# Layer-norm inverse square root moved from a Vector-engine Newton chain to a GpSimd power instruction

A Trainium2 kernel in raw Bass, reviewed for correctness before it was run.

## The reference

~~~python
import numpy as np
import jax
import jax.numpy as jnp
def _softmax(x, axis=-1):
    return jax.nn.softmax(x, axis=axis)
def _gelu(x):
    return jax.nn.gelu(x, approximate=True)
def _silu(x):
    return jax.nn.silu(x)
def _sigmoid(x):
    return jax.nn.sigmoid(x)
def _layernorm(x, axis=-1, eps=1e-05):
    m = jnp.mean(x, axis=axis, keepdims=True)
    v = jnp.var(x, axis=axis, keepdims=True)
    return (x - m) / jnp.sqrt(v + eps)
def _scatter_add(tgt, idx, src, axis=0):
    return tgt.at[idx].add(src)
def _segment_sum(src, seg, n):
    return jax.ops.segment_sum(src, seg, n)
kernel_name = 'mk_gnn_preln_d1_gnn_r64_b75b6d'
def setup_inputs(seed: int=0):
    np.random.seed(seed)
    _w = jnp.asarray
    def _rec_inputs():
        import jax
        import jax.numpy as jnp
        _gk = jax.random.key(seed)
        x = -0.000202 + 1 * jax.random.normal(jax.random.fold_in(_gk, 1), (100000, 128), jnp.float32)
        src = jax.random.randint(jax.random.fold_in(_gk, 2), (50000,), 0, 100000, jnp.int32)
        dst = jax.random.randint(jax.random.fold_in(_gk, 3), (50000,), 0, 100000, jnp.int32)
        _o = jnp.argsort(dst, stable=True)
        src = src[_o]
        dst = dst[_o]
        edge_type_4 = jax.random.randint(jax.random.fold_in(_gk, 12), (50000,), 0, 4, jnp.int32)
        return (x, src, dst, edge_type_4)
    x, src, dst, edge_type_4 = _rec_inputs()
    def _L0_gnn_setup():
        import jax, jax.numpy as jnp
        import numpy as np
        N_NODES = 50000
        N_EDGES = 10000
        HIDDEN = 128
        EDGE_TYPES = 4
        key = jax.random.key(seed)
        ks = jax.random.split(key, 12)
        H, T = (HIDDEN, EDGE_TYPES)
        s1 = 1.0 / np.sqrt(2 * H)
        s2 = 1.0 / np.sqrt(H)
        return {'x': jax.random.normal(ks[0], (N_NODES, H), dtype=jnp.float32), 'edge_index': jax.random.randint(ks[1], (2, N_EDGES), 0, N_NODES, dtype=jnp.int64), 'edge_type': jax.random.randint(ks[2], (N_EDGES,), 0, T, dtype=jnp.int64), 'W1': jax.random.uniform(ks[3], (T, 2 * H, H), jnp.float32, -s1, s1), 'b1': jax.random.uniform(ks[4], (T, H), jnp.float32, -s1, s1), 'W2': jax.random.uniform(ks[5], (T, H, H), jnp.float32, -s2, s2), 'b2': jax.random.uniform(ks[6], (T, H), jnp.float32, -s2, s2), 'W_ih': jax.random.uniform(ks[7], (3 * H, H), jnp.float32, -s2, s2), 'W_hh': jax.random.uniform(ks[8], (3 * H, H), jnp.float32, -s2, s2), 'b_ih': jax.random.uniform(ks[9], (3 * H,), jnp.float32, -s2, s2), 'b_hh': jax.random.uniform(ks[10], (3 * H,), jnp.float32, -s2, s2)}
    _L0_gnn_all = _L0_gnn_setup()
    _L0_gnn_in = {k: v for k, v in _L0_gnn_all.items() if k in ('W1', 'b1', 'W2', 'b2', 'W_ih', 'W_hh', 'b_ih', 'b_hh')}
    del _L0_gnn_all
    return {'x': x, 'src': src, 'dst': dst, 'edge_type_4': edge_type_4, 'L0_gnn_W1': _L0_gnn_in['W1'], 'L0_gnn_b1': _L0_gnn_in['b1'], 'L0_gnn_W2': _L0_gnn_in['W2'], 'L0_gnn_b2': _L0_gnn_in['b2'], 'L0_gnn_W_ih': _L0_gnn_in['W_ih'], 'L0_gnn_W_hh': _L0_gnn_in['W_hh'], 'L0_gnn_b_ih': _L0_gnn_in['b_ih'], 'L0_gnn_b_hh': _L0_gnn_in['b_hh']}
def reference(x, src, dst, edge_type_4, L0_gnn_W1, L0_gnn_b1, L0_gnn_W2, L0_gnn_b2, L0_gnn_W_ih, L0_gnn_W_hh, L0_gnn_b_ih, L0_gnn_b_hh):
    import jax
    import jax.numpy as jnp
    def _L0_gnn_ref(x, edge_index, edge_type, W1, b1, W2, b2, W_ih, W_hh, b_ih, b_hh):
        import jax, jax.numpy as jnp
        import numpy as np
        N_NODES = 50000
        N_EDGES = 10000
        HIDDEN = 128
        EDGE_TYPES = 4
        num_nodes = x.shape[0]
        src, dst = (edge_index[0], edge_index[1])
        msg_input = jnp.concatenate([x[src], x[dst]], axis=1)
        n_types = W1.shape[0]
        msgs = jnp.zeros((msg_input.shape[0], x.shape[1]), dtype=x.dtype)
        for t in range(n_types):
            h = jax.nn.relu(msg_input @ W1[t] + b1[t])
            m = h @ W2[t] + b2[t]
            msgs = msgs + jnp.where((edge_type == t)[:, None], m, jnp.zeros((), x.dtype))
        agg = jax.ops.segment_sum(msgs, dst, num_segments=num_nodes)
        gi = agg @ W_ih.T + b_ih
        gh = x @ W_hh.T + b_hh
        i_r, i_z, i_n = jnp.split(gi, 3, axis=1)
        h_r, h_z, h_n = jnp.split(gh, 3, axis=1)
        r = jax.nn.sigmoid(i_r + h_r)
        z = jax.nn.sigmoid(i_z + h_z)
        n = jnp.tanh(i_n + r * h_n)
        return (1.0 - z) * n + z * x
    edge_index = jnp.stack([src, dst])
    h = jnp.maximum(_layernorm(x, axis=-1), 0.0)
    x = x + _L0_gnn_ref(h, edge_index, edge_type_4, L0_gnn_W1, L0_gnn_b1, L0_gnn_W2, L0_gnn_b2, L0_gnn_W_ih, L0_gnn_W_hh, L0_gnn_b_ih, L0_gnn_b_hh)
    return x
_drawn_inputs = setup_inputs
def setup_inputs(seed=0):
    import zlib
    import numpy as np
    out = dict(_drawn_inputs(seed))
    spreads = {}
    factors = {'L0_gnn_b1': 27.024, 'L0_gnn_b2': 6.062, 'L0_gnn_b_hh': 4.909, 'L0_gnn_b_ih': 2.683}
    for name, (base, spread) in spreads.items():
        noise = np.random.default_rng([zlib.crc32(name.encode()), seed]).standard_normal(out[name].shape)
        drawn = base * np.exp(spread * noise) if base else spread * noise
        out[name] = jnp.asarray(drawn.astype(out[name].dtype))
    for name, factor in factors.items():
        out[name] = (out[name] * factor).astype(out[name].dtype)
    return out
~~~

## The kernel before

This version passed the check below.

Parts that the change does not touch are left out, as marked.

~~~python
from contextlib import ExitStack
import concourse.bass as bass
from concourse import mybir
F32 = mybir.dt.float32
F32R = mybir.dt.float32r
I32 = mybir.dt.int32
ALU = mybir.AluOpType
ACT = mybir.ActivationFunctionType
AX_X = mybir.AxisListType.X
P = 128
D = 128
TYPES = 4
TILES = 4
GROUP = TILES * P
HALF = GROUP // 2
WIN = 64
EPS = 1e-5
RSQRT_SEED = 0x5F3759DF
CAP_TILES = 102
CAP = CAP_TILES * P
UNITS = 2 * CAP_TILES
PITCH = 272
ROW = 2 * D + 1
TAG = 2 * D
UNROLL = 8
HEAD = 32
LAG = 20
AHEAD = 7
MARGIN = 10
LEAD = 9
LN_COLS = 32
LN_LINKS = 16
def groups_of(rows):
    return -(-rows // GROUP)
def due(value):
    return not isinstance(value, int) or value > 0
def within(g, count):
    return not isinstance(g, int) or 0 <= g < count
def uses(g, slot, ring, inc):
    return (g - slot) * (inc // ring) + inc
def pipeline(nc, eng, last, loop_end, step):
    for i in range(0, HEAD):
        step(i, i % UNROLL)
    with nc.Fori(HEAD, loop_end - UNROLL + 1, UNROLL, engines=[eng.engine], hint_back_edge=True) as i:
        for j in range(UNROLL):
            step(i + j, j)
    for i in range(loop_end, last + 1):
        step(i, i % UNROLL)
def gnn_layer(nc, x, edge_rows, dst_cols, dst_flat, types, W1, b1, W2, b2, WihT, WhhT, b_ih, b_hh, out):
    NODES = x.shape[0]
    NG = groups_of(NODES)
    EG = edge_rows.shape[1]
    ECOLS = EG * TILES
    EROWS = ECOLS * P
    SCATTERS = ECOLS // 2
    BOUNDS = 2 * NG
    BP = BOUNDS // 4
    LAST = NG - 1 + LAG + 2
    LOOP_END = (SCATTERS - LEAD) // UNROLL * UNROLL
    CHECKED = (ECOLS - 1 - TILES - MARGIN) // TILES + 1
    JUNK = TYPES * CAP
    lists = nc.dram_tensor("lists", (JUNK + EROWS, 2), I32, kind="Internal").ap()
    DENSE = TYPES * CAP
    MROWS = DENSE + NG * GROUP
    messages = nc.dram_tensor("messages", (MROWS, PITCH), F32, kind="Internal").ap()
    node_sums = nc.dram_tensor("node_sums", (NG * GROUP + P, D), F32, kind="Internal").ap()
    starts_dram = nc.dram_tensor("starts", (P * 16,), I32, kind="Internal").ap()
    ctx = ExitStack()
    with ctx:
        def sb(name, shape, dt=F32):
            return ctx.enter_context(nc.sbuf_tensor(name, shape, dt))
        def sem(name):
            return ctx.enter_context(nc.semaphore(name))
        iota_i = sb("iota_i", [P, HALF], I32)
        iota = sb("iota", [P, HALF])
        part_i = sb("part_i", [P, 1], I32)
        part = sb("part", [P, 1])
        ident = sb("ident", [P, P])
        base_i = sb("base_i", [P, 2 * NG], I32)
        base = sb("base", [P, 2 * NG])
        ones128 = sb("ones128", [P, P])
# ... lines 82 to 101 left out
        row_is = sb("row_is", [2, 2])
        records = sb("records", [P, ECOLS, 3], I32)
        dst_i = sb("dst_i", [P, ECOLS], I32)
        dst_f = sb("dst_f", [P, ECOLS])
        is_type = sb("is_type", [P, TYPES, ECOLS], F32R)
        before = sb("before", [P, TYPES, ECOLS + 1])
        stage = sb("stage", [P, UNROLL, 2, 3], I32)
        rows_now = sb("rows_now", [P, UNROLL, 2, 2], I32)
        bound_i = sb("bound_i", [P, 4], I32)
        bound = sb("bound", [P, 4])
        rank = sb("rank", [P, 4])
        rank_i = sb("rank_i", [P, 4], I32)
        base_count = sb("base_count", [P, 4, TYPES])
        count = sb("count", [P, 4, TYPES])
        starts_f = sb("starts_f", [P, 4, TYPES])
        starts_i = sb("starts_i", [P, 16], I32)
        starts_two = sb("starts_two", [BP, 2, 16], I32)
        starts = sb("starts_row", [1, 4 * BOUNDS], I32)
        limit_i = sb("limit_i", [P, 16], I32)
        limit = sb("limit", [P, 16])
        odd = sb("odd", [P, 6])
        odd_some = sb("odd_some", [P, 16])
        odd_sum = sb("odd_sum", [P, 1])
        general = sb("general", [1, 1], I32)
        needed_i = sb("needed_i", [P, CHECKED], I32)
        needed = sb("needed", [P, CHECKED])
        short = sb("short", [P, CHECKED])
        short_all = sb("short_all", [P, CHECKED])
        e_x = sb("e_x", [P, UNROLL, 4, D])
        e_h = sb("e_h", [P, 2, 4, D])
        e_ht = sb("e_ht", [P, 2, GROUP])
        e_r = sb("e_r", [P, 2, 2 * P])
        e_msg = sb("e_msg", [P, UNROLL, 2, 260], F32R)
        bn = sb("bn", [P, LN_COLS, 6])
        means = sb("means", [P, LN_COLS])
        squares = sb("squares", [P, LN_COLS])
        diff = sb("diff", [P, LN_COLS])
        quarter = sb("quarter", [P, LN_COLS])
        var = sb("var", [P, LN_COLS])
        root = sb("root", [P, LN_COLS])
        root2 = sb("root2", [P, LN_COLS])
        root_t = sb("root_t", [P, LN_COLS])
        root_u = sb("root_u", [P, LN_COLS])
        rstd = sb("rstd", [P, 2, LN_COLS])
        shift = sb("shift", [P, 2, LN_COLS])
        n_x = sb("n_x", [P, UNROLL, GROUP])
        n_h = sb("n_h", [P, 2, GROUP])
        n_xh = sb("n_xh", [P, 4, GROUP])
        n_win = sb("n_win", [P, 4, 4, 260], F32R)
        n_rel = sb("n_rel", [P, 2, 4])
        n_sel = sb("n_sel", [P, 2, 4, HALF], F32R)
        n_h_hi = sb("n_h_hi", [P, 2, GROUP], F32R)
        n_h_lo = sb("n_h_lo", [P, 2, GROUP], F32R)
        n_a_hi = sb("n_a_hi", [P, 2, GROUP], F32R)
        n_a_lo = sb("n_a_lo", [P, 2, GROUP], F32R)
        n_r = sb("n_r", [P, 2, GROUP])
        n_t = sb("n_t", [P, 2, GROUP])
        n_n = sb("n_n", [P, 2, GROUP])
# ... lines 160 to 163 left out
        def borrow(buffer, at, width):
            return buffer.rearrange("p r w -> p (r w)")[:, at:at + width]
        type_rows = borrow(n_t[:], 0, GROUP).bitcast(I32).rearrange("p (k c) -> p k c", k=TILES)
        type_rows_f = borrow(n_t[:], GROUP, GROUP).rearrange("p (k c) -> p k c", k=TILES)
        edge_cols = borrow(n_n[:], 0, 2 * ECOLS).bitcast(I32).rearrange("p (g k) -> p g k", k=2 * TILES)
        place, listed = (borrow(n_d[:], at, ECOLS) for at in (0, ECOLS))
        spot, spots = (borrow(n_e[:], at, ECOLS) for at in (0, ECOLS))
        ones_cols = borrow(n_zc[:], 0, ECOLS)
        junk_i = borrow(n_zc[:], ECOLS, ECOLS).bitcast(I32)
        type_cols = borrow(n_r[:], 0, ECOLS)
        last_f = borrow(n_xh[:], 0, ECOLS)
        last_i = borrow(n_xh[:], ECOLS + TYPES * CAP * 2 // P, ECOLS).bitcast(I32)
        zeros = borrow(n_xh[:], ECOLS, TYPES * CAP * 2 // P).bitcast(I32)
        passed = borrow(n_out[:], 0, 4 * ECOLS).rearrange("p (b c) -> p b c", b=4)
        passed_n = borrow(n_x[:], 0, 4 * ECOLS).rearrange("p (b c) -> p b c", b=4)
        found = n_t[:].rearrange("p r w -> p (r w)").bitcast(I32).rearrange("p (k b c) -> p k b c", k=2, b=4)
        found_f = n_n[:].rearrange("p r w -> p (r w)").rearrange("p (k b c) -> p k b c", k=2, b=4)
        smaller = borrow(n_zc[:], 0, 4 * P).rearrange("p (b c) -> p b c", b=4)
        mine = borrow(n_zc[:], 4 * P, 4 * P).rearrange("p (b c) -> p b c", b=4)
        pairs = borrow(n_r[:], 0, 2 * ECOLS).bitcast(I32).rearrange("p (k c) -> p k c", k=2)
        descends = borrow(n_zc[:], 0, ECOLS)
        g_x = borrow(n_d[:], 0, 2 * D).rearrange("p (k d) -> p k d", k=2)
        g_h = borrow(n_d[:], 2 * D, 2 * D).rearrange("p (k d) -> p k d", k=2)
        g_ht = borrow(n_d[:], 4 * D, 2 * D)
        g_r = borrow(n_e[:], 0, 4 * D).rearrange("p (k d) -> p k d", k=4)
        g_msg = borrow(n_e[:], 4 * D, D)
        g_spread = borrow(n_e[:], 5 * D, D)
        g_same = borrow(n_e[:], 6 * D, D)
        g_sum = borrow(n_e[:], 7 * D, D)
        g_row_out = borrow(n_xh[:], 0, 260)
        g_row_in = borrow(n_r[:], 0, D)
        g_zero = borrow(n_r[:], D, D)
        gate_word = sb("gate_word", [1, 2])
        g_idx = sb("g_idx", [P, 3], I32)
        g_types = sb("g_types", [P, TYPES])
        g_dst = sb("g_dst", [P, 1])
        g_bn = sb("g_bn", [P, 2, 6])
        g_mv = sb("g_mv", [P, 2, 2])
        g_var = sb("g_var", [P, 2])
        g_power = sb("g_power", [P, 2])
        g_rstd = sb("g_rstd", [P, 2])
        g_shift = sb("g_shift", [P, 2])
        g_tag = sb("g_tag", [P, 1])
        bank = [ctx.enter_context(nc.psum_tensor(f"bank{b}", [P, GROUP], F32)) for b in range(8)]
        BT, BA, BRZ, BHN, BIN, BE0, BE1 = (0, 1), 2, 3, 4, 5, 6, 7
        hidden_part = slice(0, 2 * P)
        message_part = slice(2 * P, 4 * P)
        s_edges = sem("s_edges")
        s_dst = sem("s_dst")
        s_types = sem("s_types")
        s_weights = sem("s_weights")
        s_last = sem("s_last")
        s_pairs = sem("s_pairs")
        s_iota = sem("s_iota")
        s_split = sem("s_split")
# ... lines 219 to 244 left out
        g_vared = sem("g_vared")
        g_rooted = sem("g_rooted")
        g_normed = sem("g_normed")
        g_turned = sem("g_turned")
# ... lines 249 to 255 left out
        g_added = sem("g_added")
        g_fetched = sem("g_fetched")
        g_summed = sem("g_summed")
        g_scattered = sem("g_scattered")
        g_loaded = sem("g_loaded")
        g_split = sem("g_split")
        g_stored = sem("g_stored")
        g_starts = sem("g_starts")
        l_staged = sem("l_staged")
        l_gated = sem("l_gated")
        l_scattered = [sem(f"l_scattered{s}") for s in range(UNROLL)]
        l_loaded = [sem(f"l_loaded{s}") for s in range(UNROLL)]
        e_gathered = [sem(f"e_gathered{s}") for s in range(UNROLL)]
        e_stored = [sem(f"e_stored{s}") for s in range(UNROLL)]
        ln_ops = sem("ln_ops")
        n_stats = sem("n_stats")
        e_tagged = sem("e_tagged")
        e_normed = sem("e_normed")
        e_turned = sem("e_turned")
        e_evaced = sem("e_evaced")
        e_hid = sem("e_hid")
        e_relued = sem("e_relued")
        e_messaged = sem("e_messaged")
        e_high = sem("e_high")
        e_low = sem("e_low")
        n_loaded = [sem(f"n_loaded{s}") for s in range(UNROLL)]
        n_windowed = [sem(f"n_windowed{s}") for s in range(4)]
        n_stored = [sem(f"n_stored{s}") for s in range(4)]
        n_normed = sem("n_normed")
        n_turned = sem("n_turned")
        n_xhed = sem("n_xhed")
# ... lines 287 to 306 left out
        N_WEIGHTS = 8
        N_SPLITS = 3
        NODE_TILES = NG * TILES
        LN_LAST = max(UNITS, NG - 1 + LAG - 8)
        LN_END = LN_LAST
        GENERAL_STEP = 14
        block = ctx.enter_context(nc.Block())
        TAIL = NODES - (NG - 1) * GROUP
        parts = [(k, min(P, TAIL - k * P)) for k in range(TILES) if TAIL > k * P]
        def unit_rows(table, q, pair_):
            two = table[2 * pair_ * CAP:2 * (pair_ + 1) * CAP, :].rearrange("(t c) w -> c t w", t=2)
            return two[bass.ds((q - pair_) * (P // 2), P), :, :]
        def scatters_before(i):
            return min(i + LEAD, LEAD - 2 + 2 * i)
        @block.sync
        def _(sp):
# ... lines 323 to 340 left out
            def load_rows(q, m):
                s = m % UNROLL
                sp.dma_start(rows_now[:, s], unit_rows(lists, q, m % 2)).then_inc(l_loaded[s], 16)
            def wait_scatters(first, last):
                for u in range(first, last):
                    sp.wait_ge(l_scattered[u % UNROLL], uses(u, u % UNROLL, UNROLL, 32))
# ... lines 347 to 379 left out
            def step(i, m):
# ... lines 381 to 394 left out
                if within(g, NG):
# ... lines 396 to 407 left out
                    for half in range(2):
                        for t in range(TYPES):
                            at = t % 2 * WIN
                            if half == 1 and t == 3 and within(g + LAG - 6, UNITS):
                                sp.wait_ge(e_tagged, g + LAG - 6)
                            sp.dma_start(n_win[at:at + WIN, s, 2 * half + t // 2, 0:ROW].bitcast(F32),
                                         messages[bass.ds(firsts[4 * half + t], WIN), 0:ROW]
# ... lines 415 to 421 left out
        def _(pool):
            G = nc.gpsimd
# ... lines 424 to 430 left out
            G.iota(needed_i[:], pattern=[[P, CHECKED]], base=P, channel_multiplier=0)
            G.memset(g_power[:], -0.5).then_inc(s_iota, 1)
            def stage_records(u, m):
                s = m % UNROLL
                if isinstance(u, int) and u >= UNROLL:
                    for k in range(4):
                        pool.wait_ge(l_scattered[s + k], uses(u - 8 + k, s + k, UNROLL, 32))
                G.tensor_copy(stage[:, s:s + 4, :, :].rearrange("p u k c -> p (u k) c"),
                              records[:, bass.ds(2 * u, 8), :]).then_inc(l_staged, 4)
# ... lines 440 to 451 left out
            def transfers_may_start(turn):
                pool.wait_ge(l_gated, turn)
                G.tensor_tensor(gate_word[:, 0:1], g_power[0:1, 0:1], g_power[0:1, 0:1], ALU.add).then_inc(l_gated, 1)
            def general_sums():
                pool.wait_ge(s_general, 1)
                with pool.If(pool.value_load(general[:], min_val=0, max_val=1) > 0):
                    pool.wait_ge(g_cleared, 16 * (NODE_TILES + 1))
                    G.tensor_tensor(gate_word[:, 1:2], g_power[0:1, 0:1], g_power[0:1, 0:1], ALU.add).then_inc(g_gated, 1)
                    with pool.Fori(0, ECOLS) as c:
                        pool.wait_ge(g_indexed, c + 1)
                        pool.wait_ge(g_gated, 3 * c + 1)
                        G.tensor_tensor(gate_word[:, 1:2], g_power[0:1, 0:1], g_power[0:1, 0:1], ALU.add).then_inc(g_gated, 1)
                        for end in range(2):
                            G.indirect_dma_start(g_x[:, end, :], None, x,
                                                 bass.IndirectOffsetOnAxis(ap=g_idx[:, end:end + 1], axis=0)
                                                 ).then_inc(g_xed, 16)
                        G.indirect_dma_start(g_sum, None, node_sums,
                                             bass.IndirectOffsetOnAxis(ap=g_idx[:, 2:3], axis=0)).then_inc(g_fetched, 16)
                        pool.wait_ge(g_vared, c + 1)
                        G.tensor_tensor(g_rstd[:], g_var[:], g_power[:], ALU.pow).then_inc(g_rooted, 1)
                        pool.wait_ge(g_summed, c + 1)
                        pool.wait_ge(g_gated, 3 * c + 2)
                        G.tensor_tensor(gate_word[:, 1:2], g_power[0:1, 0:1], g_power[0:1, 0:1], ALU.add).then_inc(g_gated, 1)
                        G.indirect_dma_start(node_sums, bass.IndirectOffsetOnAxis(ap=g_idx[:, 2:3], axis=0),
                                             g_sum, None).then_inc(g_scattered, 16)
                        pool.wait_ge(g_scattered, 16 * c + 16)
                        pool.wait_ge(g_gated, 3 * c + 3)
                        G.tensor_tensor(gate_word[:, 1:2], g_power[0:1, 0:1], g_power[0:1, 0:1], ALU.add).then_inc(g_gated, 1)
            pool.wait_ge(s_cleared, 16)
            pool.wait_ge(s_spots, 1)
            for u in (0, 4):
                stage_records(u, u)
            for u in range(scatters_before(0)):
                if u % 4 == 0:
                    pool.wait_ge(l_staged, u + 4)
                scatter(u, u)
            stage_records(8, 8)
            pool.wait_ge(s_iota, 1)
            G.tensor_tensor(gate_word[:, 0:1], g_power[0:1, 0:1], g_power[0:1, 0:1], ALU.add).then_inc(l_gated, 1)
            def units_of(i, m):
                if not isinstance(i, int):
                    return [(i + LEAD, m + LEAD)]
                return [(u, u) for u in range(scatters_before(i), min(scatters_before(i + 1), SCATTERS))]
            def step(i, m):
                units = units_of(i, m)
                if within(i, UNITS):
                    pool.wait_ge(l_loaded[m % UNROLL], uses(i, m % UNROLL, UNROLL, 16))
                    if due(i - 7):
                        pool.wait_ge(e_normed, i - 7)
                for u, k in units:
                    if k % 4 == 0:
                        pool.wait_ge(l_staged, u + 4)
                transfers_may_start(i + 1)
                for u, k in units:
                    scatter(u, k)
                if within(i, UNITS):
                    gather(i, m)
                for u, k in units_of(i + 1, m + 1):
                    if k % 4 == 0 and due(u - 7):
                        stage_records(u, k)
                if isinstance(i, int) and i == 3:
                    pool.wait_ge(s_rank_i, 1)
                    for b in range(4):
                        for k, table in enumerate((dst_flat[0:EROWS], types[0, :])):
                            G.indirect_dma_start(found[:, k, b, :], None, table.rearrange("(c p) -> c p", p=P),
                                                 bass.IndirectOffsetOnAxis(ap=rank_i[:, b:b + 1], axis=0)
                                                 ).then_inc(s_found, 16)
                if isinstance(i, int) and i == GENERAL_STEP:
                    general_sums()
            pipeline(nc, pool, LAST, LOOP_END, step)
        @block.vector
        def _(dve):
            V = nc.vector
            chain = [0]
            def link(ins):
                chain[0] += 1
                ins.then_inc(s_prep, 1)
                dve.wait_ge(s_prep, chain[0])
            def find_spots():
# ... lines 531 to 552 left out
                for t in range(TYPES):
                    if t:
                        dve.wait_ge(s_masks, t)
                    link(V.tensor_scalar(place, type_cols, float(t), None, ALU.is_equal))
                    V.scalar_tensor_tensor(out=is_type[:, t, :], in0=dst_f[:], scalar=float(NODES), in1=place,
                                           op0=ALU.is_lt, op1=ALU.mult).then_inc(s_masks, 1)
                for t in range(TYPES):
                    dve.wait_ge(s_ranked, t + 1)
# ... lines 561 to 574 left out
            def prepare_weights():
# ... lines 576 to 583 left out
                V.scalar_tensor_tensor(out=b2_rows[:], in0=b2_lo[:].bitcast(F32), scalar=row_is[:, 1:2],
                                       in1=b2_parts[:], op0=ALU.mult, op1=ALU.add).then_inc(s_edges_ready, 1)
                link(V.tensor_tensor(bsum[:], bih[:], bhh[:], ALU.add))
                V.tensor_scalar(bneg[:], bsum[:], -1.0, None, ALU.mult).then_inc(s_gates_ready, 1)
                V.tensor_scalar(base[:], base_i[:], -1.0, None, ALU.mult).then_inc(s_bases, 1)
            def rank_bounds():
                V.tensor_copy(bound[:], bound_i[:])
# ... lines 591 to 595 left out
                link(V.tensor_reduce(rank[:], passed, AX_X, ALU.add))
                V.tensor_scalar(rank_i[:], rank[:], float(ECOLS - 1), None, ALU.min).then_inc(s_rank_i, 1)
                for t in range(TYPES):
                    link(V.tensor_tensor(passed_n, passed,
# ... lines 600 to 647 left out
            def general_sums():
                dve.wait_ge(s_general, 1)
                with dve.If(dve.value_load(general[:], min_val=0, max_val=1) > 0):
                    V.memset(g_zero, 0.0).then_inc(g_blank, 1)
                    with dve.Fori(0, ECOLS) as c:
# ... lines 653 to 661 left out
                        dve.wait_ge(g_ops, 5 * c + 1)
                        V.tensor_scalar(g_spread, ones128[:], g_dst[:], None, ALU.mult).then_inc(g_spreaded, 1)
                        V.bn_aggr(g_mv[:, 0, :], g_bn[:, 0, :])
                        V.bn_aggr(g_mv[:, 1, :], g_bn[:, 1, :]).then_inc(g_ops, 1)
                        dve.wait_ge(g_ops, 5 * c + 2)
                        V.tensor_scalar(g_var[:], g_mv[:, :, 1], EPS, None, ALU.add).then_inc(g_vared, 1)
                        dve.wait_ge(g_rooted, c + 1)
                        V.scalar_tensor_tensor(out=g_shift[:], in0=g_mv[:, :, 0], scalar=-1.0, in1=g_rstd[:],
                                               op0=ALU.mult, op1=ALU.mult).then_inc(g_ops, 1)
                        dve.wait_ge(g_ops, 5 * c + 3)
                        V.tensor_scalar(g_h[:, 0, :], g_x[:, 0, :], g_rstd[:, 0:1], g_shift[:, 0:1], ALU.mult, ALU.add)
# ... lines 673 to 683 left out
                        dve.wait_ge(g_messaged, 4 * c + 1)
                        V.tensor_scalar(g_msg, bank[2][:, 0:D], g_types[:, 0:1], None, ALU.mult).then_inc(g_messaged, 1)
                        for t in range(1, TYPES):
                            dve.wait_ge(g_messaged, 4 * c + 1 + t)
# ... lines 688 to 701 left out
                    with dve.Fori(0, NODE_TILES) as n:
# ... lines 703 to 705 left out
                        dve.wait_ge(g_blank, 2 * n + 3)
                        V.tensor_scalar(g_tag[:], g_tag[:], float(P), None, ALU.add).then_inc(g_blank, 1)
                        dve.wait_ge(g_blank, 2 * n + 4)
                        V.tensor_tensor(g_row_out[:, D:2 * D].bitcast(F32R), g_row_in, g_row_out[:, 0:D],
# ... lines 710 to 715 left out
            def edge_stats(q, m):
                s, r = m % UNROLL, m % 4
                dve.wait_ge(e_gathered[s], uses(q, s, UNROLL, 64))
                for k in range(4):
                    last = V.bn_stats(bn[:, 8 * r + k, :], e_x[:, s, k, :])
                return last
            def node_stats(g, m, r):
                s = m % UNROLL
                tail = isinstance(g, int) and g == NG - 1
                dve.wait_ge(n_loaded[s], uses(g, s, UNROLL, 16) + (16 * (len(parts) - 1) if tail else 0))
                for k in range(TILES):
                    last = V.bn_stats(bn[:, 8 * r + 4 + k, :], n_x[:, s, k * D:(k + 1) * D])
                return last
            def ln_part(i, m, place):
                third = m % 4
                first = i - third - 4
                if third == 3 or not within(first, LN_END):
                    return
                slot = (m - third - 4) % UNROLL // 4
                halves = bn[:].rearrange("p k (h c) -> p k h c", h=2)
                def after(n):
                    if n or due(first):
                        dve.wait_ge(ln_ops, first * (LN_LINKS // 4) + n)
                def square(n, old):
                    after(n)
                    V.tensor_tensor(root_t[:], old, old, ALU.mult).then_inc(ln_ops, 1)
                def newton_inner(n):
                    after(n)
                    V.scalar_tensor_tensor(out=root_u[:], in0=root_t[:], scalar=-0.5, in1=var[:],
                                           op0=ALU.mult, op1=ALU.mult).then_inc(ln_ops, 1)
                def newton_outer(n, old, new):
                    after(n)
                    V.scalar_tensor_tensor(out=new, in0=root_u[:], scalar=1.5, in1=old,
                                           op0=ALU.add, op1=ALU.mult).then_inc(ln_ops, 1)
                if (third, place) == (0, 5):
                    after(0)
                    dve.wait_ge(n_stats, min(i, LN_LAST) if isinstance(i, int) else i)
                    V.scalar_tensor_tensor(out=squares[:], in0=halves[:, :, 0, 2], scalar=D * EPS, in1=halves[:, :, 1, 2],
                                           op0=ALU.add, op1=ALU.add).then_inc(ln_ops, 1)
                    V.tensor_tensor(diff[:], halves[:, :, 0, 1], halves[:, :, 1, 1], ALU.subtract).then_inc(ln_ops, 1)
                    V.tensor_tensor(means[:], halves[:, :, 0, 1], halves[:, :, 1, 1], ALU.add).then_inc(ln_ops, 1)
                elif (third, place) == (0, 6):
                    after(3)
                    V.scalar_tensor_tensor(out=quarter[:], in0=diff[:], scalar=0.25, in1=diff[:],
                                           op0=ALU.mult, op1=ALU.mult).then_inc(ln_ops, 1)
                elif (third, place) == (0, 7):
                    after(4)
                    V.scalar_tensor_tensor(out=var[:], in0=squares[:], scalar=1.0 / D, in1=quarter[:],
                                           op0=ALU.mult, op1=ALU.add).then_inc(ln_ops, 1)
                elif (third, place) == (1, 0):
                    after(5)
                    V.tensor_scalar(root[:].bitcast(I32), var[:].bitcast(I32), -0.5, float(RSQRT_SEED), ALU.mult, ALU.add
                                    ).then_inc(ln_ops, 1)
                elif (third, place) == (1, 1):
                    square(6, root[:])
                elif (third, place) == (1, 2):
                    newton_inner(7)
                elif (third, place) == (1, 3):
                    newton_outer(8, root[:], root2[:])
                elif (third, place) == (1, 4):
                    square(9, root2[:])
                elif (third, place) == (1, 5):
                    newton_inner(10)
                elif (third, place) == (2, 0):
                    newton_outer(11, root2[:], root[:])
                elif (third, place) == (2, 1):
                    square(12, root[:])
                elif (third, place) == (2, 2):
                    newton_inner(13)
                elif (third, place) == (2, 3):
                    if due(first - 4):
                        dve.wait_ge(e_normed, first - 4)
                    if due(first - LAG + 5):
                        dve.wait_ge(n_normed, first - LAG + 5)
                    newton_outer(14, root[:], rstd[:, slot, :])
                elif (third, place) == (2, 4):
                    after(15)
                    V.scalar_tensor_tensor(out=shift[:, slot, :], in0=means[:], scalar=-0.5, in1=rstd[:, slot, :],
                                           op0=ALU.mult, op1=ALU.mult).then_inc(ln_ops, 1)
            def step(i, m):
                g, s = i - LAG - 2, (m - LAG - 2) % 4
                if within(g, NG):
                    dve.wait_ge(n_back, g + 1)
                    if due(g - 3):
                        dve.wait_ge(n_stored[s], uses(g - 4, s, 4, 16))
                    V.tensor_tensor(n_out[:, s, :], n_xh[:, s, :], bank[BA][:], ALU.subtract).then_inc(n_outed, 1)
                q, s = i - 10, (m - 10) % UNROLL
                if within(q, UNITS):
                    dve.wait_ge(e_high, q + 1)
                    V.tensor_tensor(e_msg[:, s, :, D:2 * D],
                                    bank[BE1][:, message_part].rearrange("p (t d) -> p t d", t=2),
                                    e_msg[:, s, :, 0:D].bitcast(F32), ALU.subtract).then_inc(e_low, 1)
                ln_part(i, m, 0)
                g, s = i - LAG + 1, (m - LAG + 1) % 4
                if within(g, NG):
                    dve.wait_ge(n_reled, g + 1)
# ... lines 812 to 818 left out
                if within(i - 1, UNITS):
                    last = edge_stats(i - 1, m - 1)
                g, s = i - LAG, (m - LAG) % 2
                if within(g, NG):
                    dve.wait_ge(n_red, g + 1)
# ... lines 824 to 826 left out
                    V.scalar_tensor_tensor(out=n_t[:, s, :], in0=bank[BHN][:], scalar=bhh[:, 2:3], in1=n_r[:, s, :],
                                           op0=ALU.add, op1=ALU.mult).then_inc(n_ted, 1)
                ln_part(i, m, 2)
                g, s = i - LAG + 1, (m - LAG + 1) % UNROLL
                if within(g, NG):
                    dve.wait_ge(n_normed, g + 1)
                    V.tensor_tensor(n_xh[:, s % 4, :], n_h[:, s % 2, :], n_x[:, s, :], ALU.add).then_inc(n_xhed, 1)
                ln_part(i, m, 3)
# ... lines 835 to 839 left out
                if within(g, NG):
                    dve.wait_ge(n_ahi, g + 1)
                    V.tensor_tensor(n_a_lo[:, s % 2, :], bank[BA][:], n_a_hi[:, s % 2, :].bitcast(F32),
                                    ALU.subtract).then_inc(n_alo, 1)
                g, s = i - LAG, (m - LAG) % 2
                if within(g, NG):
                    dve.wait_ge(n_gate_in, g + 1)
                    dve.wait_ge(n_ted, g + 1)
                    V.tensor_tensor(n_t[:, s, :], bank[BIN][:], n_t[:, s, :], ALU.add).then_inc(n_ued, 1)
                if within(i - LAG + 8, NG):
                    last = node_stats(i - LAG + 8, m - LAG + 8, (m - 1) % 4)
                if last is not None:
                    last.then_inc(n_stats, 1)
                q, s = i - 4, (m - 4) % UNROLL
# ... lines 854 to 857 left out
                ln_part(i, m, 5)
                g, s = i - LAG, (m - LAG) % 2
                if within(g, NG):
                    dve.wait_ge(n_ned, g + 1)
                    V.tensor_tensor(n_d[:, s, :], bank[BT[s]][:], n_n[:, s, :], ALU.subtract).then_inc(n_ded, 1)
                ln_part(i, m, 6)
                if within(g, NG):
                    dve.wait_ge(n_zed, g + 1)
                    dve.wait_ge(n_ded, g + 1)
                    if due(g - 1):
                        dve.wait_ge(n_back, g - 1)
                    V.tensor_tensor(n_e[:, s, :], n_d[:, s, :], n_zc[:, s, :], ALU.mult).then_inc(n_eed, 1)
                ln_part(i, m, 7)
                if isinstance(i, int) and i == 1:
# ... lines 872 to 874 left out
                if isinstance(i, int) and i == 11:
                    check_inputs()
                if isinstance(i, int) and i == GENERAL_STEP:
                    general_sums()
            find_spots()
            prepare_weights()
            pipeline(nc, dve, LAST, LOOP_END, step)
        @block.scalar
        def _(act):
            A = nc.scalar
            act.wait_ge(s_weights, 16 * N_WEIGHTS)
            for full, high in ((whh, whh_hi), (wih, wih_hi), (b2_two, b2_hi)):
                A.activation(high[:], full[:], ACT.Copy).then_inc(s_split, 1)
            def wait_norm(i, m):
                third = (m - 7) % 4
                act.wait_ge(ln_ops, (i - 7 - third) * (LN_LINKS // 4) + LN_LINKS)
                return (m - 7) % UNROLL // 4, 8 * third
            def normalise_edges(i, m, tiles):
                q, s = i - 7, (m - 7) % UNROLL
                if not within(q, UNITS):
                    return
                slot, col = wait_norm(i, m)
                if 0 in tiles and due(q - 1):
                    act.wait_ge(e_turned, q - 1)
                for k in tiles:
                    last = A.activation(e_h[:, s % 2, k, :], e_x[:, s, k, :], ACT.Relu,
                                        scale=rstd[:, slot, col + k:col + k + 1], bias=shift[:, slot, col + k:col + k + 1])
                if 3 in tiles:
                    last.then_inc(e_normed, 1)
            def normalise_nodes(i, m, tiles):
                g, s = i - LAG + 2, (m - LAG + 2) % UNROLL
                if not within(g, NG):
                    return
                slot, col = wait_norm(i, m)
                if 0 in tiles and due(g - 1):
                    act.wait_ge(n_turned, g - 1)
                    act.wait_ge(n_xhed, g - 1)
                for k in tiles:
                    cols = slice(k * D, (k + 1) * D)
                    last = A.activation(n_h[:, s % 2, cols], n_x[:, s, cols], ACT.Relu,
                                        scale=rstd[:, slot, col + 4 + k:col + 5 + k],
                                        bias=shift[:, slot, col + 4 + k:col + 5 + k])
                if 3 in tiles:
                    last.then_inc(n_normed, 1)
            def load_x(i, m):
                g, s = i - LAG + 9, (m - LAG + 9) % UNROLL
                if not within(g, NG):
                    return
                if due(g - 7):
                    act.wait_ge(n_xhed, g - 7)
# ... lines 925 to 1020 left out
        def _(pe):
            T = nc.tensor
# ... lines 1023 to 1070 left out
            def step(i, m):
# ... lines 1072 to 1082 left out
                if within(q, UNITS):
                    pe.wait_ge(e_normed, q + 1)
                    if due(q):
                        pe.wait_ge(e_evaced, q)
# ... lines 1087 to 1090 left out
                if within(g, NG):
                    pe.wait_ge(n_normed, g + 1)
                    if due(g - 1):
                        pe.wait_ge(n_ded, g - 1)
# ... lines 1095 to 1155 left out
def kernel(**inputs):
# ... lines 1157 to 1183 left out
    args = [nc.dram_tensor(f"in_{name}", a.shape, mybir.dt.from_np(a.dtype), kind="ExternalInput").ap()
            for name, a in arrays.items()]
    out = nc.dram_tensor("out_0", arrays["x"].shape, F32, kind="ExternalOutput").ap()
# ... lines 1187 to 1190 left out
~~~

## The change

The edge and node pipelines share a batched layer norm: every four steps, 32 columns of statistics become a scale `rstd` and a `shift`. The change drops the bit-trick seed and the Newton links on the Vector engine. Instead GpSimd raises `var` to the power -0.5 in one `tensor_tensor`. Three new semaphores, `ln_vared`, `ln_rooted` and `ln_shifted`, carry the hand-over Vector to GpSimd to Vector to Scalar, and `LN_LINKS` falls to 4, so the Vector engine is relieved of most of its small instructions.

~~~diff
--- before.py
+++ after.py
@@ -14,9 +14,8 @@
 GROUP = TILES * P
 HALF = GROUP // 2
 WIN = 64
 EPS = 1e-5
-RSQRT_SEED = 0x5F3759DF
 CAP_TILES = 102
 CAP = CAP_TILES * P
 UNITS = 2 * CAP_TILES
 PITCH = 272
@@ -28,9 +27,9 @@
 AHEAD = 7
 MARGIN = 10
 LEAD = 9
 LN_COLS = 32
-LN_LINKS = 16
+LN_LINKS = 4
 def groups_of(rows):
     return -(-rows // GROUP)
 def due(value):
     return not isinstance(value, int) or value > 0
@@ -137,12 +136,8 @@
         squares = sb("squares", [P, LN_COLS])
         diff = sb("diff", [P, LN_COLS])
         quarter = sb("quarter", [P, LN_COLS])
         var = sb("var", [P, LN_COLS])
-        root = sb("root", [P, LN_COLS])
-        root2 = sb("root2", [P, LN_COLS])
-        root_t = sb("root_t", [P, LN_COLS])
-        root_u = sb("root_u", [P, LN_COLS])
         rstd = sb("rstd", [P, 2, LN_COLS])
         shift = sb("shift", [P, 2, LN_COLS])
         n_x = sb("n_x", [P, UNROLL, GROUP])
         n_h = sb("n_h", [P, 2, GROUP])
@@ -199,9 +194,9 @@
         g_dst = sb("g_dst", [P, 1])
         g_bn = sb("g_bn", [P, 2, 6])
         g_mv = sb("g_mv", [P, 2, 2])
         g_var = sb("g_var", [P, 2])
-        g_power = sb("g_power", [P, 2])
+        g_power = sb("g_power", [P, LN_COLS])
         g_rstd = sb("g_rstd", [P, 2])
         g_shift = sb("g_shift", [P, 2])
         g_tag = sb("g_tag", [P, 1])
         bank = [ctx.enter_context(nc.psum_tensor(f"bank{b}", [P, GROUP], F32)) for b in range(8)]
@@ -267,8 +262,11 @@
         l_loaded = [sem(f"l_loaded{s}") for s in range(UNROLL)]
         e_gathered = [sem(f"e_gathered{s}") for s in range(UNROLL)]
         e_stored = [sem(f"e_stored{s}") for s in range(UNROLL)]
         ln_ops = sem("ln_ops")
+        ln_vared = sem("ln_vared")
+        ln_rooted = sem("ln_rooted")
+        ln_shifted = sem("ln_shifted")
         n_stats = sem("n_stats")
         e_tagged = sem("e_tagged")
         e_normed = sem("e_normed")
         e_turned = sem("e_turned")
@@ -467,9 +465,9 @@
                                                  ).then_inc(g_xed, 16)
                         G.indirect_dma_start(g_sum, None, node_sums,
                                              bass.IndirectOffsetOnAxis(ap=g_idx[:, 2:3], axis=0)).then_inc(g_fetched, 16)
                         pool.wait_ge(g_vared, c + 1)
-                        G.tensor_tensor(g_rstd[:], g_var[:], g_power[:], ALU.pow).then_inc(g_rooted, 1)
+                        G.tensor_tensor(g_rstd[:], g_var[:], g_power[:, 0:2], ALU.pow).then_inc(g_rooted, 1)
                         pool.wait_ge(g_summed, c + 1)
                         pool.wait_ge(g_gated, 3 * c + 2)
                         G.tensor_tensor(gate_word[:, 1:2], g_power[0:1, 0:1], g_power[0:1, 0:1], ALU.add).then_inc(g_gated, 1)
                         G.indirect_dma_start(node_sums, bass.IndirectOffsetOnAxis(ap=g_idx[:, 2:3], axis=0),
@@ -491,8 +489,19 @@
             def units_of(i, m):
                 if not isinstance(i, int):
                     return [(i + LEAD, m + LEAD)]
                 return [(u, u) for u in range(scatters_before(i), min(scatters_before(i + 1), SCATTERS))]
+            def inverse_roots(i, m):
+                first = i - 5
+                if m % 4 != 1 or not within(first, LN_END):
+                    return
+                slot = (m - 5) % UNROLL // 4
+                pool.wait_ge(ln_vared, first + 4)
+                if due(first - 4):
+                    pool.wait_ge(e_normed, first - 4)
+                if due(first - LAG + 5):
+                    pool.wait_ge(n_normed, first - LAG + 5)
+                G.tensor_tensor(rstd[:, slot, :], var[:], g_power[:], ALU.pow).then_inc(ln_rooted, 4)
             def step(i, m):
                 units = units_of(i, m)
                 if within(i, UNITS):
                     pool.wait_ge(l_loaded[m % UNROLL], uses(i, m % UNROLL, UNROLL, 16))
@@ -508,8 +517,9 @@
                     gather(i, m)
                 for u, k in units_of(i + 1, m + 1):
                     if k % 4 == 0 and due(u - 7):
                         stage_records(u, k)
+                inverse_roots(i, m)
                 if isinstance(i, int) and i == 3:
                     pool.wait_ge(s_rank_i, 1)
                     for b in range(4):
                         for k, table in enumerate((dst_flat[0:EROWS], types[0, :])):
@@ -735,19 +745,8 @@
                 halves = bn[:].rearrange("p k (h c) -> p k h c", h=2)
                 def after(n):
                     if n or due(first):
                         dve.wait_ge(ln_ops, first * (LN_LINKS // 4) + n)
-                def square(n, old):
-                    after(n)
-                    V.tensor_tensor(root_t[:], old, old, ALU.mult).then_inc(ln_ops, 1)
-                def newton_inner(n):
-                    after(n)
-                    V.scalar_tensor_tensor(out=root_u[:], in0=root_t[:], scalar=-0.5, in1=var[:],
-                                           op0=ALU.mult, op1=ALU.mult).then_inc(ln_ops, 1)
-                def newton_outer(n, old, new):
-                    after(n)
-                    V.scalar_tensor_tensor(out=new, in0=root_u[:], scalar=1.5, in1=old,
-                                           op0=ALU.add, op1=ALU.mult).then_inc(ln_ops, 1)
                 if (third, place) == (0, 5):
                     after(0)
                     dve.wait_ge(n_stats, min(i, LN_LAST) if isinstance(i, int) else i)
                     V.scalar_tensor_tensor(out=squares[:], in0=halves[:, :, 0, 2], scalar=D * EPS, in1=halves[:, :, 1, 2],
@@ -759,40 +758,16 @@
                     V.scalar_tensor_tensor(out=quarter[:], in0=diff[:], scalar=0.25, in1=diff[:],
                                            op0=ALU.mult, op1=ALU.mult).then_inc(ln_ops, 1)
                 elif (third, place) == (0, 7):
                     after(4)
+                    if due(first):
+                        dve.wait_ge(ln_rooted, first)
                     V.scalar_tensor_tensor(out=var[:], in0=squares[:], scalar=1.0 / D, in1=quarter[:],
-                                           op0=ALU.mult, op1=ALU.add).then_inc(ln_ops, 1)
-                elif (third, place) == (1, 0):
-                    after(5)
-                    V.tensor_scalar(root[:].bitcast(I32), var[:].bitcast(I32), -0.5, float(RSQRT_SEED), ALU.mult, ALU.add
-                                    ).then_inc(ln_ops, 1)
-                elif (third, place) == (1, 1):
-                    square(6, root[:])
-                elif (third, place) == (1, 2):
-                    newton_inner(7)
-                elif (third, place) == (1, 3):
-                    newton_outer(8, root[:], root2[:])
-                elif (third, place) == (1, 4):
-                    square(9, root2[:])
-                elif (third, place) == (1, 5):
-                    newton_inner(10)
-                elif (third, place) == (2, 0):
-                    newton_outer(11, root2[:], root[:])
-                elif (third, place) == (2, 1):
-                    square(12, root[:])
-                elif (third, place) == (2, 2):
-                    newton_inner(13)
-                elif (third, place) == (2, 3):
-                    if due(first - 4):
-                        dve.wait_ge(e_normed, first - 4)
-                    if due(first - LAG + 5):
-                        dve.wait_ge(n_normed, first - LAG + 5)
-                    newton_outer(14, root[:], rstd[:, slot, :])
+                                           op0=ALU.mult, op1=ALU.add).then_inc(ln_vared, 4)
                 elif (third, place) == (2, 4):
-                    after(15)
+                    dve.wait_ge(ln_rooted, first + 4)
                     V.scalar_tensor_tensor(out=shift[:, slot, :], in0=means[:], scalar=-0.5, in1=rstd[:, slot, :],
-                                           op0=ALU.mult, op1=ALU.mult).then_inc(ln_ops, 1)
+                                           op0=ALU.mult, op1=ALU.mult).then_inc(ln_shifted, 4)
             def step(i, m):
                 g, s = i - LAG - 2, (m - LAG - 2) % 4
                 if within(g, NG):
                     dve.wait_ge(n_back, g + 1)
@@ -886,9 +861,9 @@
             for full, high in ((whh, whh_hi), (wih, wih_hi), (b2_two, b2_hi)):
                 A.activation(high[:], full[:], ACT.Copy).then_inc(s_split, 1)
             def wait_norm(i, m):
                 third = (m - 7) % 4
-                act.wait_ge(ln_ops, (i - 7 - third) * (LN_LINKS // 4) + LN_LINKS)
+                act.wait_ge(ln_shifted, i - 7 - third + 4)
                 return (m - 7) % UNROLL // 4, 8 * third
             def normalise_edges(i, m, tiles):
                 q, s = i - 7, (m - 7) % UNROLL
                 if not within(q, UNITS):
~~~

## The check

The check is the build for the chip, then a run in the instruction-level simulator with its race detector on. The run must end, and the outputs must be finite and agree with the reference within bounds. The ways it can end:

A. it passes
B. a data race: two accesses to the same memory (SBUF, PSUM or DRAM) that nothing orders, a PSUM bank conflict among them
C. a semaphore race: a wait that different increments can meet, or an increment or clear that is not ordered with a wait and can change what the wait sees
D. deadlock or hang: instructions wait on each other for ever, whether the build finds the cycle, the simulator stops, or the run times out
E. NaN or inf turns up in an output or on the way
F. wrong values: finite, but they differ from the reference by more than the check allows
G. a read of memory that was never written or still holds another tile's data, or an access out of bounds
H. the build refuses the kernel: no space, an operand or instruction that the hardware rules do not allow, or a check of the builder such as low-precision accumulation
I. the chip stops the program with an error

## The review, before the run

**Counts.** With 100000 nodes, `NG` is 196 and `UNITS` is 204, so `LN_END` is 207. Blocks run over `first` = 0, 4, …, 204, which is 52 blocks.
- `ln_ops` now gets four increments per block: `squares`, `diff`, `means`, `quarter`. `after(n)` waits for `first * 1 + n`, which matches at n = 0, 3 and 4.
- `ln_vared`, `ln_rooted` and `ln_shifted` each rise by 4 per block to 208, and each has a single incrementing engine.
- The last Scalar wait is at step 213: third = 2, so `i - 7 - third + 4` = 208, which is reached.
- GpSimd serves block 204 at step 209 and the Vector engine finishes it at step 210. `LAST` is 217, so both steps exist.

**Slots and residues.** `HEAD` is 32 and `LOOP_END` is 184, both multiples of 8, so m equals i mod 8 everywhere. `(m - 5) % UNROLL // 4` on GpSimd and `(m - third - 4) % UNROLL // 4` on Vector both give `first % 8 // 4`. Steps before 5 are dropped by `within`.

**`var`.** Vector writes it and GpSimd reads it after `pool.wait_ge(ln_vared, first + 4)`. The next write waits for `dve.wait_ge(ln_rooted, first)`, so it cannot overtake the read.

**`rstd`.** GpSimd overwrites a slot two blocks later. It first waits for `e_normed` at `first - 4`, which covers units through `first - 5`. It also waits for `n_normed` at `first - LAG + 5`, which covers nodes through `first - 16`. These are exactly the last users of block `first - 8`. The Vector read of the old slot precedes `ln_shifted`, then Scalar, then `e_normed`, so it is ordered as well. Scalar's read of the new `rstd` is ordered through `ln_rooted` and then `ln_shifted`.

**`shift`.** The write follows `dve.wait_ge(ln_rooted, first + 4)`, which carries GpSimd's waits on Scalar with it.

**Scratch reused on Vector.** This place deserves the least trust, because `after(0)` used to cover all sixteen links and now covers only four.
- `squares` and `quarter` are read by the `var` instruction. Its completion is implied by the `ln_rooted` wait at place (2, 4), before the next block.
- `diff` is covered by `ln_ops`.
- `means` is read by the `shift` instruction at step `first + 6`, and Vector never waits for `ln_shifted`. The next write is at step `first + 8`, place 5, directly after `dve.wait_ge(n_stats, …)`.
- For `first` = 0 that wait asks for 8, given by the statistics of step 8, later in the same in-order queue than the step-6 read. At the end the wait is capped at 207, given at step 207, and the read of block 200 was at step 206.
- The kernel already relies on a later same-engine increment to cover earlier instructions, as in the four `bn_stats` with one increment.

**Deadlock.** GpSimd at step `first + 5` waits for Vector at step `first + 4`, after its own scatters and gather of that step. Vector at step `first + 4` needs gather `first + 3`. Vector at step `first + 6` needs GpSimd step `first + 5`. The older path already tied GpSimd step i to Scalar step i - 1, so the new tie is about one step tighter. Parts of the sync engine's step are not shown. The list margin (10 columns, five scatters) against `LEAD` = 9 appears to leave room.

**Operands.** `g_power` is now [P, 32], memset before `s_iota`, which GpSimd waits for before the steps. The general path takes `g_power[:, 0:2]`. GpSimd `tensor_tensor` with `ALU.pow` was already built there. Everything is in SBUF, so the PSUM manual's ban on GpSimd access is respected. The removed tensors free more space than `g_power` adds.

**Numerics.** `var` contains EPS and a sum of non-negative terms, so the power is finite and more exact than the Newton result. Columns not yet holding statistics were read by the older chain as well.

Chances: A 86%, B 5%, C 1%, D 3%, E 1%, F 1%, G 1%, H 2%, I 0%.

Forecast: A.

## The result

The version passed the check. It also gave the right result on a Trainium2 chip.

## Why

The new hand-over holds because each shared buffer has a path in each direction, and the values on both sides match.

**Counts.** `LN_END` is 207, so 52 blocks run, `first` = 0 to 204 in fours. `ln_ops` gets four increments per block, which fits `first * (LN_LINKS // 4) + n` with `LN_LINKS = 4`. With the old 16, the Vector engine at step 8 would wait for 16 while only its own four increments had been issued, and nothing could release it. The three new semaphores rise by 4 per block to 208, the highest value waited for.

**`var`.** GpSimd reads it after `pool.wait_ge(ln_vared, first + 4)`. The next write is ordered by `dve.wait_ge(ln_rooted, first)`. That wait is a second lock: at place (2, 4) of the block before, the Vector engine already waited for the same value through `dve.wait_ge(ln_rooted, first + 4)`. The place (2, 4) wait is therefore the one that matters. It also shows that the `var` instruction finished reading `squares` and `quarter`.

**`rstd`.** Its writer moved to GpSimd, and the two reuse waits moved with it. Block `first - 8` serves edge units `first - 8` to `first - 5` and node groups `first - 19` to `first - 16`. The waits `e_normed` at `first - 4` and `n_normed` at `first - LAG + 5` reach exactly the last of each. In most blocks they are second locks: `pool.wait_ge(e_normed, i - 7)`, earlier in the same GpSimd step, asks for `first - 2` up to block 196, and the Vector engine waits for `n_normed` at `first - 14` before the `var` instruction that raises `ln_vared`. The Vector read of that slot ends before `ln_shifted`, which Scalar waits for before it normalises.

**`shift`.** In `ln_part` the Vector engine no longer waits for Scalar itself. Its write follows `ln_rooted`, and GpSimd gave that after those two waits, where they are due.

**`means`.** The Vector engine never waits for `ln_shifted`, so the read at step `first + 6` must be ordered with the write at step `first + 8` otherwise. From `first` = 12 there is a full chain. At step `first + 8` the Vector engine waits for `n_normed` to cover node group `first - 11`, ahead of place 5. Scalar normalises that group at step `first + 7`, after `ln_shifted` reached `first + 4`. For blocks 0, 4 and 8 no node group is that far, and in the lines printed the order rests on the `n_stats` wait. For block 0 it asks for 8, which comes from the statistics of step 8, behind the step-6 read in the same queue. The pass is consistent with that cover being accepted.

**No cycle.** GpSimd at step `first + 5` issues its gather, then waits for Vector step `first + 4`, which needs gather `first + 3`. Vector step `first + 6` needs GpSimd step `first + 5`. Scalar step `first + 7` needs Vector step `first + 6`. Each of these edges points back. At step 14 GpSimd enters `general_sums` with the power of block 8 already issued at step 13.

**Operands and numbers.** `memset(g_power[:], -0.5)` fills all 32 columns, and `pool.wait_ge(s_iota, 1)` precedes the steps. The general path was narrowed to `g_power[:, 0:2]`; left whole it would pair two columns with 32. For a written column `var` is a sum of non-negative terms plus EPS, so the power is finite.

**Not settled.** What fills `bn` columns before their first statistics is not in the lines printed. Whether the general path was taken in the run is not shown. None of the slips named here was run.

## On a chip

A simulator pass alone leaves open how GpSimd's `ALU.pow` rounds on silicon, for which nothing is shown, and how the added GpSimd work interleaves with the Vector engine. On the second, the Trainium skill's page "SBUF — State Buffer" says the two share a port pair as an exclusive lock, so a clash delays one of them. The one chip run reported gave the right result.

## The review in hindsight

The review was right. The step that decided it was the reuse of buffers after the long `ln_ops` chain shrank: it saw that "`after(0)` used to cover all sixteen links and now covers only four" and then found the cover for `squares`, `quarter`, `diff` and `means` one by one. Its range check on `rstd` against the block two back was exact.

Two points could be sharper. For `means` it rested every block on the `n_stats` wait, while from block 12 on the `n_normed` wait before `n_xh` gives a chain that passes through `ln_shifted`. In the lines printed, only the first three blocks depend on `n_stats`. For `var` it credited `dve.wait_ge(ln_rooted, first)`, which the earlier place (2, 4) wait already implies.

## What to carry to other kernels

When part of a chain moves to another engine, list every scratch buffer that the old chain's counter protected and find a new path for each, in both directions. Move the reuse waits together with the write they guard, and recheck them against the last unit and group of the block that held the slot. Recompute every wait that is derived from a links-per-block constant, and check the first and last blocks apart, since a chain that covers the middle may not exist there.
